# Adaptive layer-norm block with gated state scan and gated channel mixing

A Trainium2 kernel in raw Bass, and a series of changes to it. Each change is traced through the code, then its result is given.

The kernel sends NB images through a software pipeline: at step `s` of `for s in STEPS` the images `a`, `b`, `c` and `d` (`s` down to `s - 3`) are in the first norm, the state scan and gate, the second norm and mixing, and the value product with its residual. Each engine runs its own program, and only semaphores order them across engines, mostly counting one increment per image. Four PSUM slots of two halves, one bank per half, are reused under several names, such as `ps_n`, `ps_k` and `ps_v` in `slot[2]`. The sync engine stores `x2`, which has two buffers, and counts the stores of even and odd images on `s_out[0]` and `s_out[1]`. The last image is handled in pieces: its value product, gating product and stores are split into one whole half and two quarters, `v_end`.

## The inputs

The reference program's inputs, by name, type and shape:

~~~text
L0_attn_x: float32 [16, 512, 256]
L0_attn_W_in: float32 [512, 256]
L0_attn_W_state: float32 [128, 256]
L0_attn_W_dt: float32 [128, 256]
L0_attn_b_dt: float32 [128]
L0_attn_A_log: float32 [128]
L0_attn_W_C: float32 [256, 128]
L0_attn_D: float32 [256]
L0_attn_W_out: float32 [256, 256]
L0_ffn_W_r: float32 [256, 256]
L0_ffn_W_k: float32 [256, 256]
L0_ffn_W_v: float32 [256, 256]
L0_ffn_mu_r: float32 [256]
L0_ffn_mu_k: float32 [256]
L0_c: float32 [16, 256]
L0_wmod: float32 [256, 1536]
~~~

## The kernel

This version passes the check below. Parts that the changes do not touch are left out, as marked.

~~~python
from contextlib import ExitStack
import numpy as np
import concourse.bass as bass
from concourse import mybir
F32 = mybir.dt.float32
F32R = mybir.dt.float32r
BF16 = mybir.dt.bfloat16
ALU = mybir.AluOpType
ACT = mybir.ActivationFunctionType
P = 128
EPS = 1e-5
RATE_EPS = 1e-4
DT_MAX = 10.0
GATE_MIN = 0.25
def before(eng, sem, count):
    if count > 0:
        eng.wait_ge(sem, count)
def adaln_block(nc, x_tok_d, x_ch_d, w_d, wmod_d, c_d, cols_d, ident_d, out_d):
    NB, T, C = x_tok_d.shape
    CH = C // P
    TT = T // P
    NS = P
    EXP_MAX = float(np.expm1(DT_MAX))
    with ExitStack() as ctx:
        def sb(name, shape, dt=F32):
            return ctx.enter_context(nc.sbuf_tensor(name, shape, dt))
        def sem(name):
            return ctx.enter_context(nc.semaphore(name))
        def sems(name, n=CH):
            return [sem(f"{name}{i}") for i in range(n)]
# ... lines 31 to 34 left out
        IN_U, DT_STATE, GATE = 0, C, C + 2 * NS
        MIX_K, MIX_R, MIX_V, OUT = 0, C, 2 * C, 3 * C
# ... lines 37 to 59 left out
        KEY, REC = 0, 1
# ... lines 61 to 73 left out
        shift2 = sb("shift2", [P, TT])
        neg_mean2 = sb("neg_mean2", [P, TT])
        h = sb("h", [P, 2, CH, T])
        h_hi = sb("h_hi", [P, CH, T], F32R)
        h_lo = sb("h_lo", [P, CH, T], F32R)
        dt = sb("dt", [P, T])
        decay = sb("decay", [P, T])
        state = sb("state", [P, T])
        state_hi = sb("state_hi", [P, T], F32R)
        state_lo = sb("state_lo", [P, T], F32R)
        silu = sb("silu", [P, CH, T])
        z = sb("z", [P, CH, T])
        rv = sb("rv", [P, T])
        r_last = sb("r_last", [P, CH, T])
        z_hi = sb("z_hi", [P, CH, T], F32R)
        z_lo = sb("z_lo", [P, CH, T], F32R)
        prev = sb("prev", [P, 2, CH, T + 1])
        xk = sb("xk", [P, CH, T])
        xk_hi = sb("xk_hi", [P, CH, T], F32R)
        xk_lo = sb("xk_lo", [P, CH, T], F32R)
        xr = sb("xr", [P, CH, T])
        xr_hi = sb("xr_hi", [P, CH, T], F32R)
        xr_lo = sb("xr_lo", [P, CH, T], F32R)
        k_act = sb("k_act", [P, CH, T])
        k_hi = sb("k_hi", [P, CH, T], F32R)
        k_lo = sb("k_lo", [P, CH, T], F32R)
        r_gate = sb("r_gate", [P, CH, T])
        x2 = wmod[:].rearrange("p a b -> p (a b)")[:, 0:2 * CH * T].rearrange("p (q c t) -> p q c t", q=2, c=CH)
        WHOLE, LAST = 2, NB - 1
        slot = [ctx.enter_context(nc.psum_tensor(f"slot{i}", [P, CH, T], F32)) for i in range(4)]
        ps_front, ps_y = slot[0], slot[0]
        ps_o, ps_r = slot[1], slot[1]
        ps_n = slot[2]
        def ps_h(k):
            return slot[1] if 0 < k <= WHOLE else slot[0]
        def ps_gate(k):
            return slot[3] if k <= WHOLE else slot[2]
        def ps_x1(k):
            return (slot[2] if k == 0 else slot[3] if k < LAST else slot[0])[:].rearrange("p a b -> p (a b)").rearrange("p (t c) -> p t c", t=TT)
        def ps_v(k):
            return slot[3] if k < LAST else slot[2]
        def ps_k(k):
            return slot[2] if k < LAST else slot[0]
        quarter = [slice(0, T // 2), slice(T // 2, T)]
        v_end = [ps_v(LAST)[:, 1, 0:T // 2], ps_v(LAST - 1)[:, 1, T // 2:]]
        s_w, s_wgate, s_wl, s_wy = sem("w_in"), sem("w_gate_in"), sem("w_late_in"), sem("w_y_in")
        s_wmod, s_wmod2, s_cols, s_c, s_id = sem("wmod_first_in"), sem("wmod_rest_in"), sem("cols_in"), sem("c_in"), sem("ident_in")
        s_xt = sems("x_tok_in", 3)
        s_xc = sems("x_ch_in", 2)
        s_out = sems("x2_out", 2)
        zeros_ok, consts_ok, csilu_ok, front_ps, front_ok = sem("zeros_ok"), sem("consts_ok"), sem("csilu_ok"), sem("front_ps"), sem("front_ok")
        mod1_ps, mod1_ok, mod_ps, mod_ok, mod_step = sem("mod1_ps"), sem("mod1_ok"), sem("mod_ps"), sem("mod_ok"), sem("mod_step")
        rate_step, rate_exp, rate_ln, rate_ok = sem("rate_step"), sem("rate_exp"), sem("rate_ln"), sem("rate_ok")
        wsplit_hi, wsplit_lo = sem("wsplit_hi"), sem("wsplit_lo")
        wl_hi_ok, wl_lo_ok, wy_hi_ok, wy_lo_ok = sem("wl_hi_ok"), sem("wl_lo_ok"), sem("wy_hi_ok"), sem("wy_lo_ok")
        mix_step, mix_ok = sem("mix_step"), sem("mix_ok")
        t1_ps, dt_ps, b_ps, g_ps, y_ps, o_ps = sem("t1_ps"), sem("dt_ps"), sem("b_ps"), sem("g_ps"), sem("y_ps"), sem("o_ps")
        t2_ps, t3_half_ps, t3_ps, k_half_ps, k_ps, r_ps, v_half_ps, v_ps = sem("t2_ps"), sem("t3_half_ps"), sem("t3_ps"), sem("k_half_ps"), sem("k_ps"), sem("r_ps"), sem("v_half_ps"), sem("v_ps")
        xn1a_ok, h0_ok, h_ok, hhi_ok, e_ok, l_ok, decay_ok = sem("xn1a_ok"), sem("h0_ok"), sem("h_ok"), sem("hhi_ok"), sem("e_ok"), sem("l_ok"), sem("decay_ok")
        shi_ok, silu_ok, tanh_ok, khi_ok, relu_ok, kact_ok = sem("shi_ok"), sem("silu_ok"), sem("tanh_ok"), sem("khi_ok"), sem("relu_ok"), sem("kact_ok")
        scaled_ok = sem("scaled_ok")
        zhi_ok, prev_ok, xkhi_ok, xrhi_ok = sems("zhi_ok"), sems("prev_ok"), sems("xkhi_ok"), sems("xrhi_ok")
        st1_ok, mv1_ok, xn1b_ok = sem("st1_ok"), sem("mv1_ok"), sem("xn1b_ok")
        st2_ok, halves2_ok, spread2_ok, mv2_ok = sem("st2_ok"), sem("halves2_ok"), sem("spread2_ok"), sem("mv2_ok")
        xn2a_ok, xn2b_ok = sem("xn2a_ok"), sem("xn2b_ok")
        shift2_ok, half_k_ok = sem("shift2_ok"), sems("half_k_ok")
        half_relu_ok = sems("half_relu_ok")
        khi_half_ok = sems("khi_half_ok")
        clip_ok, drive_ok, state_ok, yg_ok, rv_ok = sem("clip_ok"), sem("drive_ok"), sem("state_ok"), sem("yg_ok"), sem("rv_ok")
        z_ok, x1_ok, xk_ok, xr_ok, x2_ok = sems("z_ok"), sems("x1_ok"), sems("xk_ok"), sems("xr_ok"), sems("x2_ok")
        spread1_ok, slo_ok, rstd1_ok, shift1_ok, rstd2_ok, first_ok = sem("spread1_ok"), sem("slo_ok"), sem("rstd1_ok"), sem("shift1_ok"), sem("rstd2_ok"), sem("first_ok")
        hlo_ok, zlo_ok, xklo_ok, xrlo_ok, klo_ok = sems("hlo_ok"), sems("zlo_ok"), sems("xklo_ok"), sems("xrlo_ok"), sems("klo_ok")
        def col(j):
            return cols[:, j:j + 1]
        def mod_at(j, k):
            return mod[:, j, k:k + 1]
        def live(k):
            return 0 <= k < NB
        STEPS = range(3, NB + 4)
        def split(k):
            return WHOLE <= k < LAST
        block = ctx.enter_context(nc.Block())
        @block.sync
        def _(sp):
            def load_tokens(k):
                sp.dma_start(x_tok[:, k % 3], x_tok_d[k].rearrange("(t p) c -> p t c", p=P)).then_inc(s_xt[k % 3], 16)
            def load_channels(k):
                sp.dma_start(x_ch[:, k % 2], x_ch_d[k].rearrange("(c p) t -> p c t", p=P)).then_inc(s_xc[k % 2], 16)
            load_tokens(0)
            w_early_d = w_d[:, 0:CH * 3 * C].rearrange("p (c n) -> p c n", c=CH)
            sp.dma_start(w_early[:, :, 0:GATE], w_early_d[:, :, 0:GATE]).then_inc(s_w, 16)
            wmod_cols = wmod_d.rearrange("(c p) n -> p c n", p=P)
            sp.dma_start(wmod[:, :, 0:2 * C], wmod_cols[:, :, 0:2 * C]).then_inc(s_wmod, 16)
            sp.dma_start(w_early[:, :, GATE:], w_early_d[:, :, GATE:]).then_inc(s_wgate, 16)
            load_tokens(1)
            sp.dma_start(w_y, w_d[:, CH * 7 * C:]).then_inc(s_wy, 16)
            sp.dma_start(wmod[:, :, 2 * C:], wmod_cols[:, :, 2 * C:]).then_inc(s_wmod2, 16)
            load_tokens(2)
            sp.dma_start(w_in[:, CH * 3 * C:CH * 7 * C], w_d[:, CH * 3 * C:CH * 7 * C]).then_inc(s_wl, 16)
            load_channels(0)
            load_channels(1)
            for s in range(0, NB + 4):
                a, b, d = s, s - 1, s - 3
                if live(a + 3) and live(a):
                    sp.wait_ge(xn1a_ok, a + 1)
                    sp.wait_ge(xn1b_ok, a + 1)
                    load_tokens(a + 3)
                if live(d):
                    if d < NB - 1:
                        sp.wait_ge(x2_ok[1], d + 1)
                        sp.wait_ge(x2_ok[0], d + 1)
                        sp.dma_start(out_d[d].rearrange("(c p) t -> p c t", p=P), x2[:, d % 2]).then_inc(s_out[d % 2], 16)
                    else:
                        sp.wait_ge(x2_ok[1], d + 1)
                        sp.dma_start(out_d[d, P:, quarter[0]], x2[:, d % 2, 1, quarter[0]]).then_inc(s_out[d % 2], 16)
                        sp.wait_ge(x2_ok[0], d + 1)
                        sp.dma_start(out_d[d, :P], x2[:, d % 2, 0]).then_inc(s_out[d % 2], 16)
                        sp.wait_ge(x2_ok[1], d + 2)
                        sp.dma_start(out_d[d, P:, quarter[1]], x2[:, d % 2, 1, quarter[1]]).then_inc(s_out[d % 2], 16)
                if live(b) and live(b + 2):
                    sp.wait_ge(x1_ok[0], b + 1)
                    sp.wait_ge(x1_ok[1], b + 1)
                    load_channels(b + 2)
            sp.wait_ge(s_out[0], 16 * (NB // 2))
            sp.wait_ge(s_out[1], 16 * (NB // 2 + 2))
        @block.tensor
        def _(pe):
            def half(outs, w, at, x, c, first=False, last=False):
                for d, out in enumerate(outs):
                    ins = nc.tensor.matmul(out, w[:, c, at + d * P:at + (d + 1) * P], x[:, c, :], start=first, stop=last)
                return ins
            def to_channels(out, x, tiles=range(TT)):
                for c in range(CH):
                    for t in tiles:
                        last = nc.tensor.transpose(out[:, c, t * P:(t + 1) * P], x[:, t, c * P:(c + 1) * P], ident[:])
                return last
            def modulation(first, n, out):
                for j in range(n):
                    for c in range(CH):
                        last = nc.tensor.matmul(out[:, j * NB:(j + 1) * NB], wmod[:, c, (first + j) * P:(first + j + 1) * P],
                                                c_silu[:, c * NB:(c + 1) * NB], start=(c == 0), stop=(c == CH - 1))
                return last
            def keep_warm(out, n):
                for _ in range(n):
                    nc.tensor.matmul(out, zeros[:, 0:P], zeros[:], start=True, stop=True)
# ... lines 219 to 221 left out
            def v_out(k):
                return [ps_v(k)[:, d, :] for d in range(CH)]
            def first_norm(k):
                pe.wait_ge(xn1a_ok, k + 1)
                pe.wait_ge(xn1b_ok, k + 1)
                if 0 < k <= WHOLE:
                    before(pe, x1_ok[0], k - 1)
                    before(pe, x1_ok[1], k - 1)
                else:
                    before(pe, z_ok[0], k)
                    before(pe, z_ok[1], k)
                to_channels(ps_h(k), xn1).then_inc(t1_ps, 1)
            def state_out(k):
                pe.wait_ge(state_ok, k + 1)
                for i in range(CH):
                    last = nc.tensor.matmul(ps_y[:, i, :], w_y[:, i * P:(i + 1) * P], state[:], start=True, stop=True)
                last.then_inc(y_ps, 1)
            def attention_out(k, i):
                pe.wait_ge(h_ok, k + 2)
                pe.wait_ge(z_ok[i], k + 1)
                last = half(o_out, w_late, OUT, z, i, first=(i == 0), last=(i == CH - 1))
                if i == CH - 1:
                    last.then_inc(o_ps, 1)
            def front_high(k):
                for i in range(CH):
                    half(dt_out, wf_hi, 0, h_hi, i, first=(i == 0))
                    half(dt_out, wf_lo, 0, h_hi, i)
                for i in range(CH):
                    half(b_out, wf_hi, NS, h_hi, i, first=(i == 0))
                    half(b_out, wf_lo, NS, h_hi, i)
            def gate_high(k):
                g_out = [ps_gate(k)[:, d, :] for d in range(CH)]
                for i in range(CH):
                    half(g_out, wf_hi, 2 * NS, h_hi, i, first=(i == 0))
                    half(g_out, wf_lo, 2 * NS, h_hi, i)
            def gate_low(k):
                pe.wait_ge(hlo_ok[0], k)
                pe.wait_ge(hlo_ok[1], k)
                g_out = [ps_gate(k)[:, d, :] for d in range(CH)]
                half(g_out, wf_hi, 2 * NS, h_lo, 0)
                half(g_out, wf_hi, 2 * NS, h_lo, 1, last=True).then_inc(g_ps, 1)
            def front_low(k):
                pe.wait_ge(hlo_ok[0], k)
                pe.wait_ge(hlo_ok[1], k)
                half(dt_out, wf_hi, 0, h_lo, 0)
                half(dt_out, wf_hi, 0, h_lo, 1, last=True).then_inc(dt_ps, 1)
                half(b_out, wf_hi, NS, h_lo, 0)
                half(b_out, wf_hi, NS, h_lo, 1, last=True).then_inc(b_ps, 1)
# ... lines 270 to 341 left out
            for s in STEPS:
# ... lines 343 to 374 left out
                if split(c):
                    pe.wait_ge(zlo_ok[1], c - WHOLE + 1)
                    half(o_out, wl_hi, OUT, z_lo, 1, last=True).then_inc(o_ps, 1)
                if live(b) and b > WHOLE:
                    pe.wait_ge(hhi_ok, b)
# ... lines 380 to 389 left out
                if live(d) and d < LAST:
                    pe.wait_ge(xklo_ok[1], d + 1)
                    half(k_out, wl_hi, MIX_K, xk_lo, 1, last=True).then_inc(k_ps, 1)
                if live(b) and b > WHOLE:
                    pe.wait_ge(hlo_ok[0], b)
# ... lines 395 to 399 left out
                if live(d):
                    pe.wait_ge(xrhi_ok[0], d + 1)
                    if not live(c):
                        pe.wait_ge(tanh_ok, d)
                    half(r_out, wl_hi, MIX_R, xr_hi, 0, first=True)
                    half(r_out, wl_lo, MIX_R, xr_hi, 0)
# ... lines 406 to 441 left out
                    else:
                        pe.wait_ge(relu_ok, d + 1)
                    to_channels(ps_n, xn2, range(0, TT // 2))
                if live(d):
                    pe.wait_ge(xrlo_ok[1], d + 1)
                    half(r_out, wl_hi, MIX_R, xr_lo, 1, last=True).then_inc(r_ps, 1)
                if live(c) and c < LAST:
                    pe.wait_ge(xn2b_ok, c + 1)
                    to_channels(ps_n, xn2, range(TT // 2, TT)).then_inc(t3_ps, 1)
                if d == LAST:
                    for done in xr_ok:
                        pe.wait_ge(done, d + 1)
                    for j in (0,):
                        for i in range(CH):
                            pe.wait_ge(khi_half_ok[i], 1)
                            half([v_out(d)[j]], wl_hi, MIX_V + j * P, k_hi, i, first=(i == 0))
                            half([v_out(d)[j]], wl_lo, MIX_V + j * P, k_hi, i)
                        for i in range(CH):
                            pe.wait_ge(klo_ok[i], d + 1)
                            last = half([v_out(d)[j]], wl_hi, MIX_V + j * P, k_lo, i, last=(i == CH - 1))
                        last.then_inc(v_half_ps, 1)
                    pe.wait_ge(x2_ok[0], d)
                    pe.wait_ge(x2_ok[1], d)
                    for q in range(2):
                        at = MIX_V + P
                        for i in range(CH):
                            nc.tensor.matmul(v_end[q], wl_hi[:, i, at:at + P], k_hi[:, i, quarter[q]], start=(i == 0), stop=False)
                            nc.tensor.matmul(v_end[q], wl_lo[:, i, at:at + P], k_hi[:, i, quarter[q]], start=False, stop=False)
                        for i in range(CH):
                            last = nc.tensor.matmul(v_end[q], wl_hi[:, i, at:at + P], k_lo[:, i, quarter[q]], start=False, stop=(i == CH - 1))
                        last.then_inc(v_ps, 1)
                elif live(d):
                    pe.wait_ge(khi_ok, d + 1)
                    if c == LAST:
                        pe.wait_ge(x2_ok[0], d)
                        pe.wait_ge(x2_ok[1], d)
                    for i in range(CH):
                        half(v_out(d), wl_hi, MIX_V, k_hi, i, first=(i == 0))
                        half(v_out(d), wl_lo, MIX_V, k_hi, i)
                        if c == LAST and i == 0:
                            pe.wait_ge(relu_ok, d + 1)
                            pe.wait_ge(xn2a_ok, c + 1)
                            pe.wait_ge(xn2b_ok, c + 1)
                            for j in range(CH):
                                for t in range(TT):
                                    last = nc.tensor.transpose(ps_n[:, j, t * P:(t + 1) * P], xn2[:, t, j * P:(j + 1) * P], ident[:])
                                last.then_inc(t3_half_ps if j == 0 else t3_ps, 1)
                if live(a):
                    first_norm(a)
# ... lines 491 to 504 left out
                if live(d) and d < LAST - 1:
                    pe.wait_ge(klo_ok[1], d + 1)
                    half(v_out(d), wl_hi, MIX_V, k_lo, 1, last=True).then_inc(v_ps, 1)
                if split(b):
                    pe.wait_ge(zhi_ok[1], b - WHOLE + 1)
# ... lines 510 to 515 left out
        def _(act):
# ... lines 517 to 522 left out
            act.wait_ge(rate_step, 2)
            nc.scalar.activation(rate[:, 1:2], rate[:, 0:1], ACT.Exp, scale=-1.0).then_inc(rate_exp, 1)
            act.wait_ge(rate_exp, 1)
            nc.scalar.activation(rate[:, 2:3], rate[:, 1:2], ACT.Ln, bias=1.0).then_inc(rate_ln, 1)
            def gate(k):
                act.wait_ge(r_ps, k + 1)
                before(act, rv_ok, k)
                nc.scalar.activation(r_gate[:], ps_r[:], ACT.Tanh, scale=0.5).then_inc(tanh_ok, 1)
            def ln1_apply(k):
                act.wait_ge(shift1_ok, k + 1)
                before(act, t1_ps, k)
                for t in range(TT // 2):
                    last = nc.scalar.activation(xn1[:, t, :], x_tok[:, k % 3, t, :], ACT.Identity,
                                                bias=shift1[:, k % 2, t:t + 1], scale=rstd1[:, k % 2, t:t + 1])
                last.then_inc(xn1a_ok, 1)
            def previous(mix, i, k):
                return nc.scalar.activation(prev[:, mix, i, 1:T + 1], ps_n[:, i, :], ACT.Identity,
                                            bias=mod_at(SHIFT2 + i, k), scale=mix_prev[:, mix, i, k:k + 1])
            def modulated(k, i):
                return nc.scalar.activation(h[:, k % 2, i, :], ps_h(k)[:, i, :], ACT.Identity, bias=mod_at(SHIFT1 + i, k), scale=mod_at(SCALE1 + i, k))
            def rounded_h(k):
                act.wait_ge(h_ok, k + 1)
                before(act, g_ps, k if k > 1 else 0)
                nc.scalar.copy(h_hi[:], h[:, k % 2]).then_inc(hhi_ok, 1)
            def exponential(k):
                act.wait_ge(dt_ps, k + 1)
                nc.scalar.activation(dt[:], ps_front[:, 0, :], ACT.Exp, bias=col(B_DT)).then_inc(e_ok, 1)
            def decays(k):
                act.wait_ge(clip_ok, k + 1)
                nc.scalar.activation(dt[:], dt[:], ACT.Ln, bias=1.0).then_inc(l_ok, 1)
                act.wait_ge(l_ok, k + 1)
                before(act, state_ok, k)
                if k == 0:
                    act.wait_ge(rate_ok, 1)
                nc.scalar.activation(decay[:], dt[:], ACT.Exp, scale=rate[:, 0:1]).then_inc(decay_ok, 1)
            def rounded_xk(k, i):
                act.wait_ge(xk_ok[i], k + 1)
                if i == 0:
                    before(act, k_ps, k)
                nc.scalar.copy(xk_hi[:, i], xk[:, i]).then_inc(xkhi_ok[i], 1)
            def gate_silu(k):
                act.wait_ge(g_ps, k + 1)
                before(act, yg_ok, k)
                nc.scalar.activation(silu[:], ps_gate(k)[:], ACT.Silu).then_inc(silu_ok, 1)
# ... lines 567 to 588 left out
            for at in (MIX_V, OUT):
                nc.scalar.copy(wl_hi[:, :, at:at + C], w_late[:, :, at:at + C]).then_inc(wl_hi_ok, 1)
            act.wait_ge(s_wy, 16)
            nc.scalar.copy(wy_hi[:], w_y).then_inc(wy_hi_ok, 1)
# ... lines 593 to 611 left out
            for s in STEPS:
# ... lines 613 to 655 left out
                if live(d):
# ... lines 657 to 662 left out
                    if d < LAST:
                        nc.scalar.activation(k_hi[:], k_act[:], ACT.Square).then_inc(khi_ok, 1)
                    else:
                        for i in range(CH):
                            act.wait_ge(k_half_ps if i == 0 else k_ps, 1 if i == 0 else d + 1)
                            nc.scalar.activation(k_act[:, i], ps_k(d)[:, i], ACT.Relu).then_inc(half_relu_ok[i], 1)
                            act.wait_ge(half_relu_ok[i], 1)
                            nc.scalar.activation(k_hi[:, i], k_act[:, i], ACT.Square).then_inc(khi_half_ok[i], 1)
                            nc.scalar.activation(k_act[:, i], k_act[:, i], ACT.Square).then_inc(half_k_ok[i], 1)
                if live(b):
                    if b > WHOLE:
                        gate_silu(b)
                if c == LAST:
                    act.wait_ge(shift2_ok, 1)
                    act.wait_ge(t3_ps, c)
                    for t in range(TT // 2, TT):
                        last = nc.scalar.activation(xn2[:, t, :], ps_x1(c)[:, t, :], ACT.Identity, bias=shift2[:, t:t + 1], scale=rstd2[:, c % 2, t:t + 1])
                    last.then_inc(xn2b_ok, 1)
                if live(d) and d < LAST:
                    nc.scalar.activation(k_act[:], k_act[:], ACT.Square).then_inc(kact_ok, 1)
                if live(d) and c < LAST:
                    gate(d)
                if d == LAST:
                    act.wait_ge(r_ps, d + 1)
                    before(act, rv_ok, d)
                    for i in range(CH):
                        nc.scalar.activation(r_gate[:, i], ps_r[:, i], ACT.Tanh, scale=0.5).then_inc(tanh_ok, 1)
                        act.wait_ge(tanh_ok, d + 1 + i)
                        nc.scalar.activation(r_last[:, i], r_gate[:, i], ACT.Identity, bias=mod_at(GATE2 + i, d), scale=mod_at(GATE2 + i, d)).then_inc(scaled_ok, 1)
                if live(c) and c < LAST:
                    act.wait_ge(t3_ps, c + 1)
                    before(act, xk_ok[0], c)
                    previous(KEY, 0, c)
                    before(act, xr_ok[0], c)
                    previous(REC, 0, c).then_inc(prev_ok[0], 1)
                if split(b):
                    act.wait_ge(z_ok[0], b + 1)
                    before(act, o_ps, b)
                    nc.scalar.copy(z_hi[:, 0], z[:, 0]).then_inc(zhi_ok[0], 1)
                if live(c) and c < LAST:
                    before(act, xr_ok[1], c)
# ... lines 704 to 721 left out
        def _(dve):
            def chained(sem_, ins, steps=[0]):
                steps[0] += 1
                ins.then_inc(sem_, 1)
                dve.wait_ge(sem_, steps[0])
            def statistics(x, st, st_ok):
                for t in range(TT):
                    last = nc.vector.bn_stats(st[:, t, :], x[:, t, :])
                last.then_inc(st_ok, 1)
            def mean_variance(st, mv, st_ok, halves_ok, spread_ok, mv_ok, k):
                dve.wait_ge(st_ok, k + 1)
                nc.vector.tensor_tensor(mv[:, 2, :], st[:, :, 1], st[:, :, 4], ALU.subtract)
                nc.vector.scalar_tensor_tensor(mv[:, 3, :], st[:, :, 2], EPS * C, st[:, :, 5], ALU.add, ALU.add).then_inc(halves_ok, 1)
                dve.wait_ge(halves_ok, k + 1)
                nc.vector.scalar_tensor_tensor(mv[:, 0, :], mv[:, 2, :], -0.5, st[:, :, 1], ALU.mult, ALU.add)
                if k == LAST:
                    nc.vector.scalar_tensor_tensor(neg_mean2[:], mv[:, 2, :], 0.5, st[:, :, 1], ALU.mult, ALU.subtract)
                nc.vector.scalar_tensor_tensor(mv[:, 4, :], mv[:, 2, :], 0.25, mv[:, 2, :], ALU.mult, ALU.mult).then_inc(spread_ok, 1)
                dve.wait_ge(spread_ok, k + 1)
                nc.vector.scalar_tensor_tensor(mv[:, 1, :], mv[:, 3, :], 1.0 / C, mv[:, 4, :], ALU.mult, ALU.add).then_inc(mv_ok, 1)
            def ln1_stats(k):
                dve.wait_ge(s_xt[k % 3], 16 * (k // 3 + 1))
                statistics(x_tok[:, k % 3], stats1[:, k % 2], st1_ok)
            def ln1_mean_variance(k):
                before(dve, shift1_ok, k - 1)
                dve.wait_ge(st1_ok, k + 1)
                for t in range(TT):
                    last = nc.vector.bn_aggr(mv1[:, k % 2, t, :], stats1[:, k % 2, t, :])
                last.then_inc(mv1_ok, 1)
            def ln1_apply(k):
                dve.wait_ge(shift1_ok, k + 1)
                before(dve, t1_ps, k)
                for t in range(TT // 2, TT):
                    last = nc.vector.tensor_scalar(xn1[:, t, :], x_tok[:, k % 3, t, :], rstd1[:, k % 2, t:t + 1], shift1[:, k % 2, t:t + 1], ALU.mult, ALU.add)
                last.then_inc(xn1b_ok, 1)
            def ln2_apply(k, tiles, done):
                for t in tiles:
                    last = nc.vector.tensor_scalar(xn2[:, t, :], ps_x1(k)[:, t, :], mv2[:, k % 2, 0, t:t + 1], rstd2[:, k % 2, t:t + 1], ALU.subtract, ALU.mult)
                last.then_inc(done, 1)
            def rest_of_modulation():
# ... lines 762 to 768 left out
                nc.vector.scalar_tensor_tensor(mod[:, GATE1:GATE1 + CH, :], gate_sgn[:, 0:CH], -1.0, gate_abs[:, 0:CH], ALU.add, ALU.mult)
                nc.vector.scalar_tensor_tensor(mod[:, GATE2:GATE2 + CH, :], gate_sgn[:, 6:6 + CH], -1.0, gate_abs[:, 6:6 + CH], ALU.add, ALU.mult).then_inc(mod_ok, 1)
                for mix, mu in ((KEY, MU_K), (REC, MU_R)):
                    for i in range(CH):
# ... lines 773 to 776 left out
                last.then_inc(mix_ok, 1)
            def residual(k, i):
                nc.vector.scalar_tensor_tensor(x2[:, k % 2, i], ps_v(k)[:, i], mod_at(GATE2 + i, k), x1[:, k % 3, i, :], ALU.mult, ALU.add).then_inc(x2_ok[i], 1)
            def after_attention(k):
                dve.wait_ge(o_ps, k + 1)
                dve.wait_ge(s_xc[k % 2], 16 * (k // 2 + 1))
                for i in (1, 0):
                    before(dve, x2_ok[i], k - 2)
                    nc.vector.scalar_tensor_tensor(x1[:, k % 3, i, :], ps_o[:, i, :], mod_at(GATE1 + i, k), x_ch[:, k % 2, i, :], ALU.mult, ALU.add).then_inc(x1_ok[i], 1)
            def mixed(x, mix, i, k, done):
                nc.vector.scalar_tensor_tensor(x[:, i, :], ps_n[:, i, :], mix_now[:, mix, i, k:k + 1], prev[:, mix, i, 0:T], ALU.mult, ALU.add).then_inc(done, 1)
            def clipped(k):
                dve.wait_ge(e_ok, k + 1)
                nc.vector.tensor_scalar(dt[:], dt[:], EXP_MAX, None, ALU.min).then_inc(clip_ok, 1)
            def driven(k):
                dve.wait_ge(decay_ok, k + 1)
                dve.wait_ge(b_ps, k + 1)
                nc.vector.scalar_tensor_tensor(ps_front[:, 1, :], decay[:], 1.0, ps_front[:, 1, :], ALU.subtract, ALU.mult).then_inc(drive_ok, 1)
            def scanned(k):
                dve.wait_ge(drive_ok, k + 1)
                if split(k - 1):
                    dve.wait_ge(slo_ok, k - WHOLE)
                else:
                    before(dve, y_ps, k)
                nc.vector.tensor_tensor_scan(state[:], decay[:], ps_front[:, 1, :], 0.0, ALU.mult, ALU.subtract).then_inc(state_ok, 1)
            def gated(k):
                dve.wait_ge(y_ps, k + 1)
                dve.wait_ge(silu_ok, k + 1)
                nc.vector.tensor_tensor(ps_y[:], silu[:], ps_y[:], ALU.mult).then_inc(yg_ok, 1)
                dve.wait_ge(yg_ok, k + 1)
                dve.wait_ge(h_ok, k + 1)
                for i in range(CH):
                    if split(k - 1):
                        dve.wait_ge(zlo_ok[i], k - WHOLE)
                    else:
                        before(dve, o_ps, k)
                    nc.vector.scalar_tensor_tensor(z[:, i, :], h[:, k % 2, i, :], col(D0 + i), ps_y[:, i, :], ALU.mult, ALU.add).then_inc(z_ok[i], 1)
            def after_transpose(k):
                dve.wait_ge(t2_ps, k + 1)
                statistics(ps_x1(k), stats2[:, k % 2], st2_ok)
                before(dve, rstd2_ok, k - 1)
                mean_variance(stats2[:, k % 2], mv2[:, k % 2], st2_ok, halves2_ok, spread2_ok, mv2_ok, k)
            def normalised(k):
                dve.wait_ge(rstd2_ok, k + 1)
                before(dve, t3_ps, k)
                ln2_apply(k, range(0, TT // 2), xn2a_ok)
                if k < LAST:
                    ln2_apply(k, range(TT // 2, TT), xn2b_ok)
            def mixing(k, i):
                if i == 0:
                    dve.wait_ge(first_ok, k + 1)
                dve.wait_ge(prev_ok[i], k + 1)
                for x, mix, done, low in ((xk, KEY, xk_ok, xklo_ok), (xr, REC, xr_ok, xrlo_ok))[::1 if i == 0 else -1]:
                    before(dve, low[i], k)
                    mixed(x, mix, i, k, done[i])
            def mixing_last(k):
                dve.wait_ge(first_ok, k + 1)
                for n, (x, mix, done, low) in enumerate(((xk, KEY, xk_ok, xklo_ok), (xr, REC, xr_ok, xrlo_ok))):
                    for i in range(CH):
                        dve.wait_ge(prev_ok[i], k + 1 + n)
                        dve.wait_ge(low[i], k)
                        mixed(x, mix, i, k, done[i])
# ... lines 839 to 841 left out
            dve.wait_ge(s_cols, 16)
            nc.vector.tensor_scalar(rate[:, 1:2], col(A_LOG), -1.0, None, ALU.mult).then_inc(rate_step, 1)
            dve.wait_ge(rate_step, 1)
            nc.vector.tensor_tensor(rate[:, 0:1], rate[:, 1:2], col(A_LOG), ALU.max).then_inc(rate_step, 1)
            ln1_apply(0)
            dve.wait_ge(front_ps, 1)
            nc.vector.tensor_copy(w_front[:], slot[1][:, :, 0:2 * NS]).then_inc(front_ok, 1)
            dve.wait_ge(mod1_ps, 1)
            chained(mod_step, nc.vector.tensor_copy(mod[:, 0:4, :], slot[2][:, 0, 0:4 * NB].rearrange("p (j b) -> p j b", b=NB)))
            nc.vector.tensor_scalar(mod[:, 2:4, :], mod[:, 2:4, :], 1.0, None, ALU.add).then_inc(mod1_ok, 1)
            dve.wait_ge(front_ok, 1)
            nc.vector.tensor_copy(wf_hi[:, :, 0:2 * NS], w_front[:])
# ... lines 854 to 858 left out
            dve.wait_ge(rate_ln, 1)
            nc.vector.tensor_scalar(rate[:, 0:1], col(A_LOG), 0.0, RATE_EPS, ALU.max, ALU.add).then_inc(rate_step, 1)
            dve.wait_ge(rate_step, 3)
            nc.vector.tensor_tensor(rate[:, 0:1], rate[:, 0:1], rate[:, 2:3], ALU.add).then_inc(rate_step, 1)
            dve.wait_ge(rate_step, 4)
            nc.vector.tensor_scalar(rate[:, 0:1], rate[:, 0:1], -1.0, None, ALU.mult).then_inc(rate_ok, 1)
            ln1_stats(1)
            clipped(0)
# ... lines 867 to 897 left out
            for s in STEPS:
# ... lines 899 to 906 left out
                    mixing(c, 0)
                    mixing(c, 1)
                if c == LAST:
                    mixing_last(c)
                if live(a + 2):
                    ln1_stats(a + 2)
                if d == LAST:
                    for i in (1,):
                        dve.wait_ge(half_k_ok[i], 1)
                        dve.wait_ge(khi_half_ok[i], 1)
                        dve.wait_ge(v_ps, d)
                        nc.vector.tensor_tensor(k_lo[:, i], k_act[:, i], k_hi[:, i].bitcast(F32), ALU.subtract).then_inc(klo_ok[i], 1)
                    dve.wait_ge(scaled_ok, 1)
                    dve.wait_ge(s_out[d % 2], 16 * (d // 2))
                    dve.wait_ge(v_half_ps, 1)
                    nc.vector.tensor_tensor(rv[:], r_last[:, 0], ps_v(d)[:, 0], ALU.mult).then_inc(rv_ok, 1)
                    dve.wait_ge(scaled_ok, 2)
                    for q in range(2):
                        dve.wait_ge(v_ps, d + 1 + q)
                        nc.vector.tensor_tensor(v_end[q], r_last[:, 1, quarter[q]], v_end[q], ALU.mult).then_inc(rv_ok, 1)
                        dve.wait_ge(rv_ok, d + 2 + q)
                        nc.vector.tensor_tensor(x2[:, d % 2, 1, quarter[q]], x1[:, d % 3, 1, quarter[q]], v_end[q], ALU.add).then_inc(x2_ok[1], 1)
                elif live(d):
                    dve.wait_ge(v_ps, d + 1)
                    dve.wait_ge(tanh_ok, d + 1)
                    nc.vector.scalar_tensor_tensor(ps_v(d)[:], r_gate[:], 1.0, ps_v(d)[:], ALU.add, ALU.mult).then_inc(rv_ok, 1)
                if live(a + 2):
                    ln1_mean_variance(a + 2)
                if b == LAST:
                    after_attention(b)
                if live(d) and d < LAST:
                    dve.wait_ge(rv_ok, d + 1)
                    before(dve, s_out[d % 2], 16 * (d // 2))
                    for i in range(CH):
# ... lines 941 to 952 left out
        def _(pool):
            def low_part(lo, x, hi, there, used, done, k):
                pool.wait_ge(there, k + 1)
                before(pool, used, k)
                nc.gpsimd.tensor_tensor(lo, x, hi.bitcast(F32), ALU.subtract).then_inc(done, 1)
            def ln1_scale(k):
                pool.wait_ge(mv1_ok, k + 1)
                before(pool, xn1a_ok, k - 1)
                before(pool, xn1b_ok, k - 1)
                nc.gpsimd.tensor_scalar(spread1[:, k % 2, 0, :], mv1[:, k % 2, :, 0], -1.0, None, ALU.mult)
                nc.gpsimd.tensor_scalar(spread1[:, k % 2, 1, :], mv1[:, k % 2, :, 1], EPS, None, ALU.add).then_inc(spread1_ok, 1)
                pool.wait_ge(spread1_ok, k + 1)
                nc.gpsimd.tensor_tensor(rstd1[:, k % 2], spread1[:, k % 2, 1, :], half_neg[:], ALU.pow).then_inc(rstd1_ok, 1)
                pool.wait_ge(rstd1_ok, k + 1)
                nc.gpsimd.tensor_tensor(shift1[:, k % 2], spread1[:, k % 2, 0, :], rstd1[:, k % 2], ALU.mult).then_inc(shift1_ok, 1)
            def weight_low_part(n, at):
                pool.wait_ge(wl_hi_ok, n)
                nc.gpsimd.tensor_tensor(wl_lo[:, :, at:at + C], w_late[:, :, at:at + C], wl_hi[:, :, at:at + C].bitcast(F32), ALU.subtract).then_inc(wl_lo_ok, 1)
            nc.gpsimd.memset(zeros[:], 0.0).then_inc(zeros_ok, 1)
            pool.wait_ge(consts_ok, 1)
            def second_scale(k):
                pool.wait_ge(mv2_ok, k + 1)
                before(pool, xn2a_ok, k - 1)
                before(pool, xn2b_ok, k - 1)
                nc.gpsimd.tensor_tensor(rstd2[:, k % 2], mv2[:, k % 2, 1, :], half_neg[:], ALU.pow).then_inc(rstd2_ok, 1)
                if k == LAST:
                    pool.wait_ge(rstd2_ok, k + 1)
                    nc.gpsimd.tensor_tensor(shift2[:], neg_mean2[:], rstd2[:, k % 2], ALU.mult).then_inc(shift2_ok, 1)
                if k == 0:
                    pool.wait_ge(mix_ok, 1)
                for x_done in (*xk_ok, *xr_ok):
                    before(pool, x_done, k)
                nc.gpsimd.tensor_copy(prev[:, :, :, 0], mix_first[:, :, :, k]).then_inc(first_ok, 1)
            def low_state(k):
                pool.wait_ge(shi_ok, k - WHOLE + 1)
                pool.wait_ge(y_ps, k)
                nc.gpsimd.tensor_tensor(state_lo[:], state[:], state_hi[:].bitcast(F32), ALU.subtract).then_inc(slo_ok, 1)
            def low_h(k):
                for i in range(CH):
                    pool.wait_ge(hhi_ok, k)
                    pool.wait_ge(g_ps, k)
                    nc.gpsimd.tensor_tensor(h_lo[:, i], h[:, k % 2, i], h_hi[:, i].bitcast(F32), ALU.subtract).then_inc(hlo_ok[i], 1)
            ln1_scale(0)
            ln1_scale(1)
# ... lines 997 to 1003 left out
            weight_low_part(4, OUT)
            pool.wait_ge(wy_hi_ok, 1)
            nc.gpsimd.tensor_tensor(wy_lo[:], w_y, wy_hi[:].bitcast(F32), ALU.subtract).then_inc(wy_lo_ok, 1)
            for s in STEPS:
                a, b, c, d = s, s - 1, s - 2, s - 3
# ... lines 1009 to 1023 left out
                if split(b) and b > WHOLE:
                    low_state(b)
                if live(a + 1):
                    ln1_scale(a + 1)
                if d == LAST:
                    pool.wait_ge(half_k_ok[0], 1)
                    pool.wait_ge(khi_half_ok[0], 1)
                    pool.wait_ge(v_ps, d)
                    nc.gpsimd.tensor_tensor(k_lo[:, 0], k_act[:, 0], k_hi[:, 0].bitcast(F32), ALU.subtract).then_inc(klo_ok[0], 1)
                elif live(d):
                    for i in range(CH):
                        low_part(k_lo[:, i], k_act[:, i], k_hi[:, i], kact_ok, v_ps, klo_ok[i], d)
                if d == LAST:
                    pool.wait_ge(rv_ok, d + 1)
                    pool.wait_ge(s_out[d % 2], 16 * (d // 2))
                    nc.gpsimd.tensor_tensor(x2[:, d % 2, 0], rv[:], x1[:, d % 3, 0, :], ALU.add).then_inc(x2_ok[0], 1)
                if split(b):
                    for i in range(CH):
                        pool.wait_ge(zhi_ok[i], b - WHOLE + 1)
                        pool.wait_ge(o_ps, b)
                        nc.gpsimd.tensor_tensor(z_lo[:, i], z[:, i], z_hi[:, i].bitcast(F32), ALU.subtract).then_inc(zlo_ok[i], 1)
def kernel(**inputs):
    import concourse.bacc as bacc
    from concourse.bass_utils import run_bass_kernel_spmd
    a = {name.replace("L0_", "").replace("attn_", "").replace("ffn_", ""): np.asarray(v) for name, v in inputs.items()}
    C = a["x"].shape[2]
    def halves(w):
        return w.reshape(-1, P, w.shape[1]).transpose(1, 0, 2).reshape(P, -1)
# ... lines 1052 to 1068 left out
    aps = [nc.dram_tensor(name, v.shape, F32, kind="ExternalInput").ap() for name, v in arrays.items()]
    out = nc.dram_tensor("x2_out", arrays["x_ch_in"].shape, F32, kind="ExternalOutput").ap()
# ... lines 1071 to 1074 left out
~~~

## The check

Each version is built for the chip and then run in the instruction-level simulator with its race detector on. The run must end, and the outputs must be finite and agree with the reference within bounds. A version can fail by a data race (a PSUM bank conflict among them), a semaphore race, a deadlock, NaN or inf, wrong values, a read of memory that it has not written, or a refusal by the build. The simulator fills memory that was never written with NaN and refuses most reads of bytes that still belong to an earlier tile.

## Change 1, to the kernel above

~~~diff
--- before.py
+++ after.py
@@ -451,7 +451,7 @@
                 if d == LAST:
                     for done in xr_ok:
                         pe.wait_ge(done, d + 1)
-                    for j in (0,):
+                    for j in range(CH):
                         for i in range(CH):
                             pe.wait_ge(khi_half_ok[i], 1)
                             half([v_out(d)[j]], wl_hi, MIX_V + j * P, k_hi, i, first=(i == 0))
~~~

The change makes the loop over `j` in the `d == LAST` value product run for both channel halves, so `v_out(d)[1]` is also computed in full before the `v_end` products and `v_half_ps` is raised twice. Two things are to be checked: whether `slot[2][:, 1]` has no pending reader when its first matmul starts, and whether `v_half_ps` at 1 still means `v_out(d)[0]` is complete.

`ps_v(LAST)` is `slot[2]`, the slot that `ps_n` also names. Both halves last held the transposed `xn2` of image `LAST`. `mixing_last` reads them for `xk` and then for `xr`, and each `xr` op waits on `prev_ok[i]` at `k + 2`, behind the scalar engine's `previous` reads. The tensor engine's `pe.wait_ge(done, d + 1)` over both `xr_ok` stands ahead of the whole `j` loop, so no reader of `slot[2][:, 1]` is left when `j = 1` starts. The sums it leaves there are never read: the first matmul into `v_end[0]` has `start=True` and opens a new group in that bank.

`v_half_ps` becomes 1 on the last `k_lo` matmul of `j = 0` and 2 on that of `j = 1`. The Trainium skill's TensorE page says that matmuls complete in program order, so the value 1 comes only after `v_out(d)[0]` is complete. `dve.wait_ge(v_half_ps, 1)` then guards a read of `ps_v(d)[:, 0]` alone, while `j = 1` writes the other half's bank.

Verdict: it passes the check.

Result: the version passed the check.

## Change 2, to the kernel above

~~~diff
--- before.py
+++ after.py
@@ -195,7 +195,7 @@
                     sp.wait_ge(x1_ok[1], b + 1)
                     load_channels(b + 2)
             sp.wait_ge(s_out[0], 16 * (NB // 2))
-            sp.wait_ge(s_out[1], 16 * (NB // 2 + 2))
+            sp.wait_ge(s_out[1], 16 * (NB // 2 + 1))
         @block.tensor
         def _(pe):
             def half(outs, w, at, x, c, first=False, last=False):
~~~

The change lowers the sync engine's closing wait on `s_out[1]` from `16 * (NB // 2 + 2)` to `16 * (NB // 2 + 1)`. Two things are to be checked: whether the new count equals the total that all DMAs on `s_out[1]` add, and whether every one of the last image's three stores to `out_d` has landed before the kernel ends.

With NB even, `LAST` is odd, and `s_out[1]` collects the stores of NB // 2 odd images. All but the last issue one store each, NB // 2 - 1 in total. The last issues three: the first quarter of the upper channels, the lower channels, and the second quarter. Each adds 16, so the total is `16 * (NB // 2 + 2)`, and the new count is one store short of it.

Before the last image's `x2` is written, `dve.wait_ge(s_out[d % 2], 16 * (d // 2))` has seen all NB // 2 - 1 earlier stores land. The three last stores add 48 to that, and the closing wait asks for 32 of the 48. Between them stand waits on `x2_ok` but none on `s_out[1]`, so all three can be in flight together. The Trainium skill's DMA page states that completion is not FIFO per issuing engine and that a partial count on one semaphore shared by DMAs in flight cannot tell whose data has landed.

The wait can thus be met by different pairs of stores, or by a mixture of increments, and the kernel can end with part of `out_d[d]` unwritten.

Verdict: it fails with a semaphore race.

Result: the version failed with a semaphore race.

~~~text
SemaphoreRace: SP (I-5451) waits for semaphore $115 x2_out1 >= 144, which can be met by SP (I-190) (incremented it to 128), SP (I-192) (incremented it to 144) and also by SP (I-192) (incremented it to 144), SP (I-194) (incremented it to 160): on hardware the wait may pass after either.
~~~

## Change 3, to the kernel above

~~~diff
--- before.py
+++ after.py
@@ -115,7 +115,7 @@
         def ps_k(k):
             return slot[2] if k < LAST else slot[0]
         quarter = [slice(0, T // 2), slice(T // 2, T)]
-        v_end = [ps_v(LAST)[:, 1, 0:T // 2], ps_v(LAST - 1)[:, 1, T // 2:]]
+        v_end = [slot[2][:, 1, 0:T // 2], slot[1][:, 1, T // 2:]]
         s_w, s_wgate, s_wl, s_wy = sem("w_in"), sem("w_gate_in"), sem("w_late_in"), sem("w_y_in")
         s_wmod, s_wmod2, s_cols, s_c, s_id = sem("wmod_first_in"), sem("wmod_rest_in"), sem("cols_in"), sem("c_in"), sem("ident_in")
         s_xt = sems("x_tok_in", 3)
~~~

The change names the slots of `v_end` directly and places its second quarter in `slot[1][:, 1, T // 2:]` instead of `slot[3]`. Two things are to be checked: whether the last `Tanh` read of `ps_r[:, 1]` is ordered before the first matmul into `v_end[1]`, and whether the vector engine's work on `v_end[0]` shares no bank with the matmuls into `v_end[1]`.

`ps_r` is `slot[1]`, and for the last image the scalar engine reads `ps_r[:, 1]` in its second `Tanh`, after `r_ps` reaches `d + 1`. The tensor engine raises `r_ps` itself, so only a wait after that point could order it behind this read. Up to `v_end[1]` those waits are `xr_ok`, `khi_half_ok`, `klo_ok` and `x2_ok`. `xr_ok` comes from `mixing_last`, a step earlier. `khi_half_ok` and `half_k_ok`, from which `klo_ok` follows, are raised by `Square` activations ahead of both `Tanh` in the scalar program. `x2_ok` at `d` is met by image `LAST - 1`. None of them reaches the second `Tanh`.

`v_end[0]` lies in `slot[2][:, 1]` and `v_end[1]` in `slot[1][:, 1]`. The vector engine's product and sum on the first quarter therefore share no bank with the matmuls of the second.

The conflict is in `slot[1][:, 1]`: the first matmul into `v_end[1]` can write that bank while `Tanh` reads it. The Trainium skill's PSUM page says that the hardware does not arbitrate this, and here the bytes overlap too.

Verdict: it fails with a data race.

Result: the version failed with a data race.

~~~text
PsumBankConflict: PSUM bank conflict (core 0): PE WRITE(slot1) and the earlier Activation READ(slot1) both use PSUM bank 3, partitions 0-31, and nothing orders them: the earlier instruction is Activation instruction #390 and engine PE is only synchronized with Activation instructions through #387. Two engines may not access one 2048-byte PSUM bank within the same 32-partition quadrant at the same time, reads included and whether or not their bytes overlap (here partitions 0-127 on Activation and 0-127 on PE): the bank is one single-ported RAM per partition and the hardware does not arbitrate. On trn2 the NEFF runs to completion and NRT reports TRAINIUM_NC_ERROR_TYPE_PSUM_COLLISION (NRT_EXEC_COMPLETED_WITH_ERR, code 1004), a colliding read can return corrupted data and a colliding Activation or DVE write is mostly dropped; measured for every pairing of a PE write, an Activation read or write and a DVE read or write in one block, clean across quadrants and across banks. Order the two with a semaphore wait, or put them on different banks. (neuron-cc's scheduler fences such pairs, in a pass concourse does not run; Tile serializes the accesses to each PSUM bank.)
[cut]
~~~
